# A change to a kernel

A Trainium2 kernel in raw Bass for eight cores. Each change is traced through the code before it is run; then its result is given, and at the end why.

## The inputs

From the reference program:

~~~python
kernel_name = 'mk_seq_preln_d1_jaxref_4096_1a0668'
def setup_inputs(seed: int = 0):
    np.random.seed(seed)
    _w = jnp.asarray
    def _L0_attn_setup():
        import jax, jax.numpy as jnp
        import numpy as np
        H = 4096
        D = H // 4
        key = jax.random.key(seed)
        k1, k2, k3, k4, k5 = jax.random.split(key, 5)
        x = jax.random.normal(k1, (4, 4096, H), dtype=jnp.float32)
        s_in = 1.0 / np.sqrt(H)
        Wqkv = jax.random.normal(k2, (H, 3 * D), dtype=jnp.float32) * s_in
        bqkv = jax.random.normal(k3, (3 * D,), dtype=jnp.float32) * 0.01
        Wo = jax.random.normal(k4, (D, H), dtype=jnp.float32) * (1.0 / np.sqrt(D))
        bo = jax.random.normal(k5, (H,), dtype=jnp.float32) * 0.01
        return {'x': x, 'Wqkv': Wqkv, 'bqkv': bqkv, 'Wo': Wo, 'bo': bo}
    _L0_attn_in = _L0_attn_setup()
    def _L0_ffn_setup():
        import jax, jax.numpy as jnp
        import numpy as np
        GROUP = 128
        def dequant(q, scales, zeros):
            out_dim, in_dim = q.shape
            g = in_dim // GROUP
            w = (q.astype(jnp.float32).reshape(out_dim, g, GROUP) - zeros[:, :, None]) * scales[:, :, None]
            return w.reshape(out_dim, in_dim)
        key = jax.random.key(seed)
        ks = jax.random.split(key, 10)
        H, I = (4096, 11008)
        B, S = (64, 1)
        inp = {'x': jax.random.normal(ks[0], (B, S, H), dtype=jnp.float32), 'gate_qweight': jax.random.randint(ks[1], (I, H), 0, 16, dtype=jnp.int32), 'gate_scales': jax.random.uniform(ks[2], (I, H // GROUP), dtype=jnp.float32) * 0.02, 'gate_zeros': jax.random.uniform(ks[3], (I, H // GROUP), dtype=jnp.float32) * 16.0, 'up_qweight': jax.random.randint(ks[4], (I, H), 0, 16, dtype=jnp.int32), 'up_scales': jax.random.uniform(ks[5], (I, H // GROUP), dtype=jnp.float32) * 0.02, 'up_zeros': jax.random.uniform(ks[6], (I, H // GROUP), dtype=jnp.float32) * 16.0, 'down_qweight': jax.random.randint(ks[7], (H, I), 0, 16, dtype=jnp.int32), 'down_scales': jax.random.uniform(ks[8], (H, I // GROUP), dtype=jnp.float32) * 0.02, 'down_zeros': jax.random.uniform(ks[9], (H, I // GROUP), dtype=jnp.float32) * 16.0}
        return inp
    _L0_ffn_in = _L0_ffn_setup()
    _d = {
        "L0_attn_x": _L0_attn_in["x"],
        "L0_attn_Wqkv": _L0_attn_in["Wqkv"],
        "L0_attn_bqkv": _L0_attn_in["bqkv"],
        "L0_attn_Wo": _L0_attn_in["Wo"],
        "L0_attn_bo": _L0_attn_in["bo"],
        "L0_ffn_gate_qweight": _L0_ffn_in["gate_qweight"],
        "L0_ffn_gate_scales": _L0_ffn_in["gate_scales"],
        "L0_ffn_gate_zeros": _L0_ffn_in["gate_zeros"],
        "L0_ffn_up_qweight": _L0_ffn_in["up_qweight"],
        "L0_ffn_up_scales": _L0_ffn_in["up_scales"],
        "L0_ffn_up_zeros": _L0_ffn_in["up_zeros"],
        "L0_ffn_down_qweight": _L0_ffn_in["down_qweight"],
        "L0_ffn_down_scales": _L0_ffn_in["down_scales"],
        "L0_ffn_down_zeros": _L0_ffn_in["down_zeros"],
    }
    _x0 = _d["L0_attn_x"]
    _d["L0_attn_x"] = jax.random.normal(jax.random.fold_in(jax.random.key(seed), 1), (4, 2048, 4096), dtype=_x0.dtype)
    del _x0
    return _d
~~~

## The kernel

This version passes the check below. Parts that the changes do not touch are left out, as marked.

~~~python
import contextlib
import numpy as np
import ml_dtypes
import concourse.bass as bass
import concourse.mybir as mybir
from concourse.bass_utils import run_bass_kernel_spmd
F32 = mybir.dt.float32
BF16 = mybir.dt.bfloat16
U16 = mybir.dt.uint16
AF = mybir.ActivationFunctionType
ALU = mybir.AluOpType
AX = mybir.AxisListType
H = 4096
S = 2048
TOK = 1024
D = 1024
FI = 11008
NHC = H // 128
NDC = D // 128
NIC = FI // 128
EPS = 1e-5
QSCALE = 1.0 / 32.0
IKINDS = ((0, 64, 0, 2), (64, 16, 64, 8), (80, 4, 80, 32), (84, 2, 84, 64))
NM = NIC
NPR = NM // 2
U_A11, U_A12, U_A22, U_S1, U_S3, U_S2, U_S4 = range(7)
NSLOT = 11
def pos(k, m):
    if m == 0:
        return {"a0": 1, "b1": 2, "c3": 3, "a2": 4, "a4": 5, "a5": 7, "c6": 8}[k]
    if k == "a0":
        return 7 * m - 1
    n = 7 * m + {"c3": 2, "a2": 3, "b1": 4, "a4": 5, "a5": 7, "c6": 8}[k]
    return n - 1 if m == NM - 1 and k in ("a5", "c6") else n
READER = {U_A11: "a0", U_A12: "b1", U_A22: "c6", U_S1: "a4", U_S3: "c3", U_S2: "a2", U_S4: "a5"}
KCH = [(b, 8, 0) for b in range(0, 64, 8)] + [(64, 8, 1), (72, 8, 1), (80, 4, 2), (84, 2, 3)]
DST = [(jo, ci) for ci in range(12) for jo in range(4)] + [(jo, ci) for jo in range(4, NHC) for ci in range(12)]
DSZ = []
for _jo, _ci in DST:
    if (_jo, KCH[_ci][2]) not in DSZ:
        DSZ.append((_jo, KCH[_ci][2]))
DSZ_LAST = [max(x for x, (jo, ci) in enumerate(DST) if (jo, KCH[ci][2]) == s) for s in DSZ]
WSEQ = list(range(24)) + list(range(8, 24))
def qk_order(w, t):
    if w < 2:
        return 2 * t + w
    return 2 * w + t if w < 16 else 32 + 2 * (w - 24) + t
def build_nc():
    nc = bass.Bass("TRN2", target_bir_lowering=False)
    def dram(name, shape, dtype, kind):
        return nc.dram_tensor(name, shape, dtype, kind=kind).ap()
# ... lines 52 to 66 left out
    with contextlib.ExitStack() as ctx:
        def sem(name):
            return ctx.enter_context(nc.semaphore(name))
        def sems(name, n):
            return [sem(f"{name}{i}") for i in range(n)]
        base = [16512]
        def const(name, cols, dt, size):
            t = nc.alloc_sbuf_tensor_at(name, [128, cols], dt, offset=base[0])
            base[0] += (cols * size + 31) // 32 * 32
            return t
        s_ones = const("ones", 128, BF16, 2)
        s_id = const("ident_sb", 128, BF16, 2)
# ... lines 79 to 90 left out
        def at(name, kib, cols, dt):
            return nc.alloc_sbuf_tensor_at(name, [128, cols], dt, offset=org + int(kib * 1024))
        s_x = [at("x0", 16, 32 * 512, BF16), at("x1", 148, 32 * 512, BF16),
               at("x2", 64, 32 * 512, BF16), at("x3", 96, 32 * 512, BF16)]
# ... lines 95 to 110 left out
        s_r1q = [at(f"r1q{i}", 189.5 + i, 512, BF16) for i in range(4)]
        s_rr = [at(f"rr{i}", 193.5 + 2 * i, 512, F32) for i in range(4)]
        s_t2 = [at("l2t0", 32, 512, F32), at("l2t1", 96, 512, F32)]
        s_rs2 = [at("l2r0", 34, 512, F32), at("l2r1", 98, 512, F32)]
        s_mr2 = [at("l2m0", 36, 512, F32), at("l2m1", 100, 512, F32)]
        s_xh1 = at("xg_hi1", 201.5, 512, BF16)
        s_xf1 = at("xg_f1", 202.5, 512, F32)
        s_xh2 = at("xg_hi2", 204.5, 512, BF16)
        s_xfd = at("xg_fd", 193.5, 512, F32)
        s_xhd = at("xg_hid", 195.5, 512, BF16)
        s_b11, s_t3, s_b12, s_b21, s_t1, s_b22, s_t4 = (at(n, 16 * i, 16 * 512, BF16) for i, n in enumerate(
            ("b11", "t3", "b12", "b21", "t1", "b22", "t4")))
        s_tt2 = at("t2", 32, 16 * 512, BF16)
        s_wsl = [at(f"wsl{i}", 112 + 4 * i, 2048, BF16) for i in range(NSLOT)]
        s_a21 = at("a21", 156, 2048, BF16)
        s_stg = [at("stg0", 160, 4096, U16), at("stg1", 168, 4096, U16)]
        s_sz = [at(f"sz{i}", 176 + 2 * i, 512, F32) for i in range(2)]
        s_bf = at("b_f", 180, 256, F32)
        s_bh = at("b_h", 181, 256, BF16)
        s_bw = [at(f"b_w{i}", 181.5 + 0.5 * i, 256, BF16) for i in range(2)]
        s_xg1, s_xg2, s_xgd = (at(n, 182.5 + i, 512, BF16) for i, n in enumerate(("xg1", "xg2", "xgd")))
        s_s1 = [at(f"s1_{i}", 185.5 + 2 * i, 512, F32) for i in range(2)]
        s_s2 = at("s2", 189.5, 512, F32)
        s_s4 = at("s4", 191.5, 512, F32)
        s_sg11, s_sg12, s_sg21, s_sg22 = (at(f"sg{i}", 193.5 + 2 * i, 512, F32) for i in range(4))
        s_hao = at("hao", 201.5, 2 * TOK, BF16)
        s_ha = at("ha", 0, NIC * TOK, BF16)
        s_dsz = [at(f"dsz{i}", 172 + i, 256, F32) for i in range(6)]
        s_dst = [at(f"dstg{i}", 178 + 2 * i, 1024, U16) for i in range(3)]
        s_dtm = [at(f"dtmp{i}", 184 + 4 * i, 1024, F32) for i in range(2)]
        s_dwt = [at(f"dwt{i}", 192 + 2 * i, 1024, BF16) for i in range(4)]
        s_acc = [at(f"acc{i}", 200 + 2 * i, 512, F32) for i in range(2)]
        bk = [ctx.enter_context(nc.psum_tensor(f"bank{i}", [128, 512], F32)) for i in range(8)]
        ld_id, ld_grp, ld_bias, v_cst, a_bq = sem("ld_id"), sem("ld_grp"), sem("ld_bias"), sem("v_cst"), sem("a_bq")
        ld_x = [sems(f"ld_x{c}_", 4) for c in range(4)]
        ld_w, t_vu = sems("ld_w", 3), sem("t_vu")
        v_sq, t_s, a_ln, v_ln, v_nm, v_xn = (sem("v_sq"), sem("t_s"), sem("a_ln"), sem("v_ln"),
                                             sem("v_nm"), sem("v_xn"))
        t_qk, a_qk, t_v, a_v = sem("t_qk"), sem("a_qk"), sem("t_v"), sem("a_v")
        t_sc, v_mx, v_nmx, a_x, v_rs, v_ri = (sem("t_sc"), sem("v_mx"), sem("v_nmx"), sem("a_x"),
                                              sem("v_rs"), sem("v_ri"))
        t_t, a_t, v_t, t_pv, a_o, t_ot, v_ot = (sem("t_t"), sem("a_t"), sem("v_t"), sem("t_pv"),
                                                sem("a_o"), sem("t_ot"), sem("v_ot"))
        ld_wo, ld_xo, t_d, v_r1, st_r1 = sems("ld_wo", 8), sems("ld_xo", 4), sem("t_d"), sem("v_r1"), sems("st_r1", 4)
        a_rb, t_st, a_l2, v_l2 = sem("a_rb"), sem("t_st"), sem("a_l2"), sem("v_l2")
        ld_rr, v_m2, v_n2 = sems("ld_rr", 4), sem("v_m2"), sem("v_n2")
        ld_stg, ld_sz, v_w, v_b, t_p = sems("ld_stg", 2), sems("ld_sz", 2), sem("v_w"), sem("v_b"), sem("t_p")
        a_s, v_c, a_g, v_h, st_ha = sem("a_s"), sem("v_c"), sem("a_g"), sem("v_h"), sem("st_ha")
        v_t2, t_xg, a_xg, v_xg = sem("v_t2"), sem("t_xg"), sem("a_xg"), sem("v_xg")
        ld_ha, ld_dsz, ld_dst = sems("ld_ha", 11), sems("ld_dsz", 6), sems("ld_dst", 3)
        v_ds, v_dd, t_dc, v_y = sem("v_ds"), sem("v_dd"), sem("t_dc"), sem("v_y")
        ld_acc, st_y = sems("ld_acc", 2), sems("st_y", 2)
        def wslot(m, u):
            return s_wsl[(7 * m + u + 4) % NSLOT]
        def last_reader(m, u):
            if u >= 4:
                return pos(READER[u - 4], m - 1) if m >= 1 else 0
            return pos(READER[u + 3], m - 2) if m >= 2 else 0
        T_ALL = pos("c6", NM - 1)
        def dbank(jo, t):
            return bk[((6, 7), (0, 1), (2, 4), (3, 5))[jo % 4][t]]
        def prog_sync(e):
            e.dma_start(out=s_id[:], in_=d_id).then_inc(ld_id, 16)
            e.dma_start(out=s_grp[:], in_=d_grp).then_inc(ld_grp, 16)
            e.dma_start(out=s_msk[:], in_=d_msk).then_inc(ld_grp, 16)
            def load_weights(m):
                if m >= 2:
                    e.wait_ge(v_b, 3 * (m - 2) + 1)
                e.dma_start(out=s_sz[m % 2][:], in_=d_gusz[m // 2, m % 2]).then_inc(ld_sz[m % 2], 16)
                for i in range(2):
                    if m >= 1:
                        e.wait_ge(v_w, 8 * (m - 1) + (2 if i == 0 else 4))
                    e.dma_start(out=s_stg[i][:], in_=d_gu[2 * (m // 2) + i, m % 2]).then_inc(ld_stg[i], 16)
            def load_xo(n):
                t, j = n // NHC, n % NHC
                if n >= 4:
                    e.wait_ge(v_r1, n - 3)
                e.dma_start(out=s_xo[n % 4][:],
                            in_=d_x[t, j // 8, :, (j % 8) * 512:(j % 8 + 1) * 512]).then_inc(ld_xo[n % 4], 16)
            def load_rr(m):
                t, j = m // NHC, m % NHC
                e.wait_ge(st_r1[m % 4], 16 * (m // 4 + 1))
                if m >= 4:
                    e.wait_ge(v_n2, m - 3)
                e.dma_start(out=s_rr[m % 4][:],
                            in_=d_r1[:, j, t * 512:(t + 1) * 512]).then_inc(ld_rr[m % 4], 16)
            e.wait_ge(t_pv, 16)
            for n in range(4):
                load_xo(n)
            load_weights(0)
            for n in range(4, 2 * NHC):
                load_xo(n)
                if n == 24:
                    load_weights(1)
                if n >= 36:
                    load_rr(n - 36)
            for m in range(28, 2 * NHC):
                load_rr(m)
            for m in range(2, NM):
                load_weights(m)
            e.wait_ge(v_w, 8 * (NM - 1) + 4)
            e.wait_ge(v_b, 3 * NM)
            for x, (jo, ci) in enumerate(DST):
                b, n, kind = KCH[ci]
                z = DSZ.index((jo, kind))
                if x == min(y for y, (j2, c2) in enumerate(DST) if j2 == jo and KCH[c2][2] == kind):
                    if z >= 6:
                        e.wait_ge(v_dd, DSZ_LAST[z - 6] + 1)
                    e.dma_start(out=s_dsz[z % 6][:], in_=d_dsz[jo, :, kind * 256:(kind + 1) * 256]).then_inc(
                        ld_dsz[z % 6], 16)
                if x == 1:
                    e.wait_ge(t_p, T_ALL)
                if x >= 3:
                    e.wait_ge(v_ds, x - 2)
                e.dma_start(out=s_dst[x % 3][:, 0:n * 128],
                            in_=d_dq[jo, :, b * 128:(b + n) * 128]).then_inc(ld_dst[x % 3], 16)
        def prog_vector(e):
            e.memset(s_ones[:], 1.0).then_inc(v_cst, 1)
            e.memset(s_eps[:], EPS).then_inc(v_cst, 1)
            for c in range(4):
                s1, s2 = (bk[4], bk[5]) if c % 2 == 0 else (bk[6], bk[7])
                for j in range(NHC):
                    n = c * NHC + j
                    if j % 8 == 0:
                        e.wait_ge(ld_x[c][j // 8], 16)
                    if n >= 2:
                        e.wait_ge(t_s, n - 1)
                    xc = s_x[c][:, j * 512:(j + 1) * 512]
                    e.tensor_mul(out=s_xsq[n % 2][:], in0=xc, in1=xc).then_inc(v_sq, 1)
                e.wait_ge(a_ln, 2 * c + 1)
                e.scalar_tensor_tensor(out=s_st[:], in0=s2[:], scalar=1.0 / H, in1=s_st[:],
                                       op0=ALU.mult, op1=ALU.subtract).then_inc(v_ln, 1)
                e.wait_ge(a_ln, 2 * c + 2)
                e.reciprocal(out=s_st[:], in_=s_st[:]).then_inc(v_ln, 1)
# ... lines 245 to 259 left out
            def row_max(qt):
                for kc in range(4):
                    e.wait_ge(t_sc, 4 * qt + kc + 1)
                    e.reduce_max(out=s_mx[:, 4 * qt + kc: 4 * qt + kc + 1], in_=bk[kc][:],
                                 axis=AX.X).then_inc(v_mx, 1)
                e.wait_ge(v_mx, 4 * qt + 4)
                e.reduce_max(out=s_nm[:, qt:qt + 1], in_=s_mx[:, 4 * qt:4 * qt + 4],
                             axis=AX.X, negate=True).then_inc(v_nmx, 1)
            def row_sum(qt):
                e.wait_ge(a_x, 4 * qt + 4)
                e.reduce_sum(out=s_rs[:, qt:qt + 1], in_=s_sum[:, 4 * qt:4 * qt + 4],
                             axis=AX.X).then_inc(v_rs, 1)
                e.wait_ge(v_rs, qt + 1)
                e.reciprocal(out=s_ri[:, qt:qt + 1], in_=s_rs[:, qt:qt + 1]).then_inc(v_ri, 1)
            def ot_out(qt):
                e.wait_ge(t_ot, qt + 1)
                o3 = s_ot[qt // 4][:].rearrange("p (c t) -> p c t", c=8)[:, :, (qt % 4) * 128:(qt % 4 + 1) * 128]
                e.tensor_tensor(out=o3, in0=bk[4][:].bitcast(BF16).rearrange("p (c t) -> p c t", c=8),
                                in1=s_bqkv[:, 16:24].unsqueeze(2).to_broadcast([128, 8, 128]),
                                op=ALU.add).then_inc(v_ot, 1)
# ... lines 280 to 292 left out
            def deq(m, tile, half, out):
                e.scalar_tensor_tensor(
                    out=out[:].rearrange("p (k o) -> p k o", k=16),
                    in0=s_stg[tile][:, half * 2048:(half + 1) * 2048].rearrange("p (k o) -> p k o", k=16),
                    scalar=8.0,
                    in1=s_sz[m % 2][:, tile * 128:(tile + 1) * 128].unsqueeze(1).to_broadcast([128, 16, 128]),
                    op0=ALU.subtract, op1=ALU.mult).then_inc(v_w, 1)
            def slot_free(m, u):
                if last_reader(m, u) > 0:
                    e.wait_ge(t_p, last_reader(m, u))
            def make_a11(m):
                e.wait_ge(ld_sz[m % 2], 16 * (m // 2 + 1))
                e.wait_ge(ld_stg[0], 16 * (m + 1))
                slot_free(m, U_A11)
                if m >= 1:
                    e.wait_ge(v_w, 8 * m)
                deq(m, 0, 0, wslot(m, U_A11))
            def make_a12(m):
                slot_free(m, U_A12)
                deq(m, 0, 1, wslot(m, U_A12))
            def make_a21(m):
                e.wait_ge(ld_stg[1], 16 * (m + 1))
                deq(m, 1, 0, s_a21)
            def make_a22(m):
                slot_free(m, U_A22)
                deq(m, 1, 1, wslot(m, U_A22))
            def make_s1(m):
                slot_free(m, U_S1)
                e.wait_ge(v_w, 8 * m + 4)
                e.tensor_add(out=wslot(m, U_S1)[:], in0=s_a21[:], in1=wslot(m, U_A22)[:]).then_inc(v_w, 1)
            def make_s3(m):
                slot_free(m, U_S3)
                e.tensor_sub(out=wslot(m, U_S3)[:], in0=wslot(m, U_A11)[:], in1=s_a21[:]).then_inc(v_w, 1)
            def make_s2(m):
                slot_free(m, U_S2)
                e.wait_ge(v_w, 8 * m + 5)
                e.tensor_sub(out=wslot(m, U_S2)[:], in0=wslot(m, U_S1)[:], in1=wslot(m, U_A11)[:]).then_inc(v_w, 1)
            def make_s4(m):
                slot_free(m, U_S4)
                e.wait_ge(v_w, 8 * m + 7)
                e.tensor_sub(out=wslot(m, U_S4)[:], in0=wslot(m, U_A12)[:], in1=wslot(m, U_S2)[:]).then_inc(v_w, 1)
            def make_b(m):
                if m >= 1:
                    e.wait_ge(v_b, 3 * m)
                e.scalar_tensor_tensor(out=s_bf[:], in0=s_sz[m % 2][:, 256:512], scalar=8.0,
                                       in1=s_sz[m % 2][:, 0:256], op0=ALU.subtract, op1=ALU.mult).then_inc(v_b, 1)
                e.wait_ge(v_b, 3 * m + 1)
                e.tensor_copy(out=s_bh[:], in_=s_bf[:]).then_inc(v_b, 1)
                e.wait_ge(v_b, 3 * m + 2)
                if m >= 2:
                    e.wait_ge(t_p, pos("c6", m - 2))
                e.scalar_tensor_tensor(out=s_bw[m % 2][:], in0=s_bh[:], scalar=s_msk[:, 0:1], in1=s_bf[:],
                                       op0=ALU.mult, op1=ALU.add).then_inc(v_b, 1)
            def norm_mul(m):
                e.wait_ge(ld_rr[m % 4], 16 * (m // 4 + 1))
                rr = s_rr[m % 4][:]
                e.tensor_mul(out=rr, in0=rr, in1=s_rs2[m // NHC][:]).then_inc(v_m2, 1)
            def norm_sub(m):
                t, j = m // NHC, m % NHC
                e.wait_ge(v_m2, m + 1)
                xn = ((s_b11, s_b21), (s_b12, s_b22))[t][j // 16]
                e.tensor_sub(out=xn[:, (j % 16) * 512:(j % 16 + 1) * 512], in0=s_rr[m % 4][:],
                             in1=s_mr2[t][:]).then_inc(v_n2, 1)
            def ln2_stats(t):
                s1, s2 = bk[4 + t], bk[6 + t]
                e.wait_ge(a_l2, 2 * t + 1)
                e.scalar_tensor_tensor(out=s_t2[t][:], in0=s2[:], scalar=1.0 / H, in1=s_t2[t][:],
                                       op0=ALU.mult, op1=ALU.subtract).then_inc(v_l2, 1)
                e.wait_ge(a_l2, 2 * t + 2)
                e.reciprocal(out=s_rs2[t][:], in_=s_t2[t][:]).then_inc(v_l2, 1)
                e.wait_ge(v_l2, 3 * t + 2)
                e.scalar_tensor_tensor(out=s_mr2[t][:], in0=s1[:], scalar=1.0 / H, in1=s_rs2[t][:],
                                       op0=ALU.mult, op1=ALU.mult).then_inc(v_l2, 1)
                e.wait_ge(v_l2, 3 * t + 3)
            e.wait_ge(v_ot, 8)
            for n in range(2 * NHC):
                j = n % NHC
                e.wait_ge(t_d, n + 1)
                e.wait_ge(ld_xo[n % 4], 16 * (n // 4 + 1))
                if n >= 4:
                    e.wait_ge(st_r1[n % 4], 16 * (n // 4))
                    e.wait_ge(a_rb, 2 * (n - 4) + 2)
                e.scalar_tensor_tensor(out=s_r1c[n % 4][:], in0=bk[n % 4][:], scalar=s_bo[:, j:j + 1],
                                       in1=s_xo[n % 4][:], op0=ALU.add, op1=ALU.add).then_inc(v_r1, 1)
                if n == 6:
                    e.wait_ge(ld_grp, 32)
                    make_a11(0)
                if n == 8:
                    make_a12(0)
                if n == 10:
                    make_a21(0)
                if n == 12:
                    make_a22(0)
                if n == 14:
                    make_s1(0)
                if n == 16:
                    make_s3(0)
                if n == 18:
                    make_s2(0)
                if n == 20:
                    make_s4(0)
                if n == 22:
                    make_b(0)
                if n == 35:
                    ln2_stats(0)
                if n >= 36:
                    norm_mul(n - 36)
                    if n >= 37:
                        norm_sub(n - 37)
            for m in range(28, NHC):
                norm_mul(m)
                norm_sub(m - 1)
            norm_sub(NHC - 1)
            ln2_stats(1)
            e.wait_ge(v_n2, NHC)
            for m in range(NHC, 2 * NHC):
                norm_mul(m)
                if m > NHC:
                    norm_sub(m - 1)
                if m == NHC + 12:
                    e.wait_ge(a_xg, 2)
                    e.scalar_tensor_tensor(out=s_xg1[:], in0=s_xh1[:], scalar=s_msk[:, 1:2], in1=bk[6][:],
                                           op0=ALU.mult, op1=ALU.add).then_inc(v_xg, 1)
            norm_sub(2 * NHC - 1)
            for i in range(4):
                e.wait_ge(st_r1[i], 16 * 16)
            e.wait_ge(a_rb, 4 * NHC)
            e.wait_ge(v_n2, 2 * NHC)
            for i in range(2):
                w = slice(i * 4096, (i + 1) * 4096)
                e.tensor_sub(out=s_t3[:, w], in0=s_b22[:, w], in1=s_b12[:, w]).then_inc(v_t2, 1)
            for i in range(2):
                w = slice(i * 4096, (i + 1) * 4096)
                e.tensor_sub(out=s_t1[:, w], in0=s_b12[:, w], in1=s_b11[:, w]).then_inc(v_t2, 1)
            e.wait_ge(a_xg, 3)
            e.scalar_tensor_tensor(out=s_xg2[:], in0=s_xh2[:], scalar=s_msk[:, 1:2], in1=bk[7][:],
                                   op0=ALU.mult, op1=ALU.add).then_inc(v_xg, 1)
            e.tensor_tensor(out=s_xfd[:], in0=s_xf1[:], in1=bk[7][:], op=ALU.subtract).then_inc(v_xg, 1)
            e.wait_ge(v_t2, 4)
            for i in range(2):
                w = slice(i * 4096, (i + 1) * 4096)
                e.tensor_sub(out=s_tt2[:, w], in0=s_b22[:, w], in1=s_t1[:, w]).then_inc(v_t2, 1)
            e.wait_ge(v_xg, 3)
            e.tensor_copy(out=s_xhd[:], in_=s_xfd[:]).then_inc(v_xg, 1)
            e.wait_ge(v_t2, 6)
            for i in range(2):
                w = slice(i * 4096, (i + 1) * 4096)
                e.tensor_sub(out=s_t4[:, w], in0=s_b21[:, w], in1=s_tt2[:, w]).then_inc(v_t2, 1)
            e.wait_ge(v_xg, 4)
            e.scalar_tensor_tensor(out=s_xgd[:], in0=s_xhd[:], scalar=s_msk[:, 1:2], in1=s_xfd[:],
                                   op0=ALU.mult, op1=ALU.add).then_inc(v_xg, 1)
            def add_c11(m):
                e.wait_ge(t_p, pos("b1", m))
                e.wait_ge(a_s, 3 * m + 1)
                e.tensor_tensor(out=s_s1[m % 2][:], in0=bk[3 * (m % 2) + 1][:], in1=s_s1[m % 2][:],
                                op=ALU.add).then_inc(v_c, 1)
            def add_c22(m):
                e.wait_ge(t_p, pos("c3", m))
                e.wait_ge(a_s, 3 * m + 3)
                e.tensor_tensor(out=s_s4[:], in0=bk[3 * (m % 2) + 2][:], in1=s_s4[:], op=ALU.add).then_inc(v_c, 1)
            def add_c21(m):
                e.wait_ge(t_p, pos("c6", m))
                e.wait_ge(a_s, 3 * m + 2)
                e.tensor_tensor(out=s_s2[:], in0=bk[3 * (m % 2) + 2][:], in1=s_s2[:], op=ALU.add).then_inc(v_c, 1)
            def gated(pr, i, up, sg, a):
                e.wait_ge(a_g, 4 * pr + a)
                if pr >= 1 and a == 1:
                    e.wait_ge(st_ha, 16 * pr)
                e.tensor_tensor(out=s_hao[:, i * 512:(i + 1) * 512], in0=up[:], in1=sg[:],
                                op=ALU.mult).then_inc(v_h, 1)
            for m in range(NM + 1):
                if 1 <= m < NM:
                    make_s4(m)
                if m >= 1:
                    add_c21(m - 1)
                    if m % 2 == 0:
                        e.wait_ge(v_c, 3 * m)
                        gated((m - 1) // 2, 2, s_s2, s_sg21, 4)
# ... lines 471 to 507 left out
            def down_mul(x):
                jo, ci = DST[x]
                b, n, kind = KCH[ci]
                z = DSZ.index((jo, kind))
                if x >= 4:
                    e.wait_ge(t_dc, x - 3)
                e.wait_ge(v_ds, x + 1)
                e.tensor_tensor(
                    out=s_dwt[x % 4][:, 0:n * 128].rearrange("p (k o) -> p k o", k=n),
                    in0=s_dtm[x % 2][:, 0:n * 128].rearrange("p (k o) -> p k o", k=n),
                    in1=s_dsz[z % 6][:, 0:128].unsqueeze(1).to_broadcast([128, n, 128]),
                    op=ALU.mult).then_inc(v_dd, 1)
            def down_out(jo):
                for t in range(2):
                    n = 2 * jo + t
                    e.wait_ge(t_dc, DST.index((jo, 11)) + 1)
                    e.wait_ge(ld_acc[n % 2], 16 * (n // 2 + 1))
                    e.tensor_tensor(out=s_acc[n % 2][:], in0=dbank(jo, t)[:], in1=s_acc[n % 2][:],
                                    op=ALU.add).then_inc(v_y, 1)
            e.wait_ge(v_h, 4 * NPR)
            for x in range(len(DST)):
                down_sub(x)
                if x >= 1:
                    down_mul(x - 1)
                if x >= 4 and DST[x - 4][1] == 11:
                    down_out(DST[x - 4][0])
            down_mul(len(DST) - 1)
# ... lines 535 to 537 left out
        def prog_scalar(e):
# ... lines 539 to 543 left out
            def ln_root(c):
                s1 = bk[4] if c % 2 == 0 else bk[6]
                e.wait_ge(t_s, NHC * (c + 1))
                if c >= 1:
                    e.wait_ge(v_ln, 4 * c)
                e.activation(out=s_st[:], in_=s1[:], func=AF.Square, bias=0.0, scale=1.0 / H).then_inc(a_ln, 1)
                e.wait_ge(v_ln, 4 * c + 1)
                e.activation(out=s_st[:], in_=s_st[:], func=AF.Sqrt, bias=s_eps[:, 0:1],
                             scale=1.0).then_inc(a_ln, 1)
            def qk_out(w, t):
                u = WSEQ[w]
                half = 0 if w < 24 else 1
                b = bk[(w % 2) * 2 + t]
                e.wait_ge(t_qk, qk_order(w, t) + 1)
                if u < 8:
                    e.activation(out=s_q[:, u * TOK + t * 512: u * TOK + (t + 1) * 512], in_=b[:],
                                 func=AF.Identity, bias=s_bq[:, u:u + 1], scale=QSCALE).then_inc(a_qk, 1)
                else:
                    e.activation(out=s_k[half][:, (u - 8) * TOK + t * 512: (u - 8) * TOK + (t + 1) * 512],
                                 in_=b[:], func=AF.Identity, bias=s_bqkv[:, u:u + 1],
                                 scale=1.0).then_inc(a_qk, 1)
            def v_out(half):
                for fh in range(2):
                    for t in range(8):
                        e.wait_ge(t_v, 16 * half + 8 * fh + t + 1)
                        e.activation(out=s_v[half][:, t * D + fh * 512: t * D + (fh + 1) * 512], in_=bk[t][:],
                                     func=AF.Identity, bias=0.0, scale=1.0).then_inc(a_v, 1)
# ... lines 571 to 588 left out
            def exps(qt):
                e.wait_ge(v_nmx, qt + 1)
                if qt >= 2:
                    e.wait_ge(t_t, 2 * qt - 2)
                for kc in range(4):
                    e.activation(out=s_p[qt % 2][:, kc * 512:(kc + 1) * 512], in_=bk[kc][:], func=AF.Exp,
                                 bias=s_nm[:, qt:qt + 1], scale=1.0,
                                 accum_out=s_sum[:, 4 * qt + kc: 4 * qt + kc + 1]).then_inc(a_x, 1)
# ... lines 597 to 612 left out
            def ln2_root(t):
                e.wait_ge(t_st, 2 * NHC * (t + 1))
                e.wait_ge(t_d, NHC * (t + 1))
                e.activation(out=s_t2[t][:], in_=bk[4 + t][:], func=AF.Square, bias=0.0,
                             scale=1.0 / H).then_inc(a_l2, 1)
                e.wait_ge(v_l2, 3 * t + 1)
                e.activation(out=s_t2[t][:], in_=s_t2[t][:], func=AF.Sqrt, bias=s_eps[:, 0:1],
                             scale=1.0).then_inc(a_l2, 1)
# ... lines 621 to 634 left out
            def hold_s1(m):
                pr = m // 2
                e.wait_ge(t_p, pos("a0", m))
                if m >= 2:
                    e.wait_ge(a_g if m % 2 == 0 else v_h, 4 * (pr - 1) + 1)
                e.activation(out=s_s1[m % 2][:], in_=bk[3 * (m % 2)][:], func=AF.Identity, bias=0.0,
                             scale=1.0).then_inc(a_s, 1)
            def hold_s2(m):
                e.wait_ge(t_p, pos("a2", m))
                if m >= 1:
                    e.wait_ge(a_g if m % 2 == 1 else v_h, 4 * ((m - 1) // 2) + 4)
                e.activation(out=s_s2[:], in_=bk[3 * (m % 2)][:], func=AF.Identity, bias=0.0,
                             scale=1.0).then_inc(a_s, 1)
            def hold_s4(m):
                e.wait_ge(t_p, pos("a4", m))
                if m >= 1:
                    e.wait_ge(a_g if m % 2 == 1 else v_h, 4 * ((m - 1) // 2) + 2)
                e.activation(out=s_s4[:], in_=bk[3 * (m % 2)][:], func=AF.Identity, bias=0.0,
                             scale=1.0).then_inc(a_s, 1)
            def silu(pr, sg, gate, a):
                if pr >= 1:
                    e.wait_ge(v_h, 4 * (pr - 1) + a)
                e.activation(out=sg[:], in_=gate[:], func=AF.Silu, bias=0.0, scale=1.0).then_inc(a_g, 1)
# ... lines 658 to 676 left out
        def prog_tensor(e):
            e.wait_ge(v_cst, 2)
            def ln_sums(c, j0, j1):
                s1, s2 = (bk[4], bk[5]) if c % 2 == 0 else (bk[6], bk[7])
                if c >= 2 and j0 == 0:
                    e.wait_ge(v_ln, 4 * (c - 1))
                for j in range(j0, j1):
                    if j % 8 == 0:
                        e.wait_ge(ld_x[c][j // 8], 16)
                    e.matmul(out=s1[:], lhsT=s_ones[:], rhs=s_x[c][:, j * 512:(j + 1) * 512],
                             start=(j == 0), stop=(j == NHC - 1))
                    e.wait_ge(v_sq, c * NHC + j + 1)
                    e.matmul(out=s2[:], lhsT=s_ones[:], rhs=s_xsq[j % 2][:],
                             start=(j == 0), stop=(j == NHC - 1)).then_inc(t_s, 1)
            def qk_group(w, t):
                c = t if w < 24 else 2 + t
                if t == 0 or w < 2:
                    e.wait_ge(ld_w[w % 3], 16 * (w // 3 + 1))
# ... lines 695 to 705 left out
            def v_units(w0):
                half = 0 if w0 == 16 else 1
                for w in range(w0, w0 + 8):
                    fh, jq = (w - w0) // 4, (w - w0) % 4
                    e.wait_ge(ld_w[w % 3], 16 * (w // 3 + 1))
                    for t in range(8):
                        if jq == 0:
                            if fh == 1:
                                e.wait_ge(a_v, 16 * half + t + 1)
                            elif t < 4:
                                e.wait_ge(a_qk, 32 if half == 0 else 48)
                            elif half == 0:
                                e.wait_ge(v_ln, 16)
                            else:
                                e.wait_ge(a_v, 8 + t + 1)
                        xc = s_x[2 * half + t // 4]
# ... lines 722 to 750 left out
            def scores(qt, kc):
                if qt == 0:
                    e.wait_ge(a_v, 24 + kc + 1)
                    e.wait_ge(a_qk, 48)
                else:
                    e.wait_ge(a_x, 4 * (qt - 1) + kc + 1)
                for dc in range(NDC):
                    last = e.matmul(out=bk[kc][:],
                                    lhsT=s_q[:, dc * TOK + qt * 128: dc * TOK + (qt + 1) * 128],
                                    rhs=s_k[kc // 2][:, dc * TOK + (kc % 2) * 512: dc * TOK + (kc % 2 + 1) * 512],
                                    start=(dc == 0), stop=(dc == NDC - 1))
                last.then_inc(t_sc, 1)
            def p_transposes(qt, half):
# ... lines 764 to 768 left out
                elif qt == 1:
                    e.wait_ge(a_t, 1)
                else:
                    e.wait_ge(v_ot, qt - 1)
                for jj in range(8):
# ... lines 774 to 777 left out
            def o_transposes(qt):
                e.wait_ge(a_o, 2 * qt + 2)
                e.wait_ge(a_t, min(qt + 2, 8))
                for dt in range(NDC):
                    last = e.transpose(out=bk[4][:].bitcast(BF16)[:, dt * 128:(dt + 1) * 128],
                                       in_=s_o[qt % 2][:, dt * 128:(dt + 1) * 128], identity=s_id[:])
                last.then_inc(t_ot, 1)
            def weighted_sum(qt):
                e.wait_ge(a_t, qt + 1)
                e.wait_ge(v_t, qt + 1)
                for dh in range(2):
                    if qt >= 1:
                        e.wait_ge(a_o, 2 * (qt - 1) + dh + 1)
                    for kt in range(16):
                        last = e.matmul(out=bk[6 + dh][:],
                                        lhsT=s_pt[qt % 2][:, kt * 128:(kt + 1) * 128],
                                        rhs=s_v[kt // 8][:, (kt % 8) * D + dh * 512: (kt % 8) * D + (dh + 1) * 512],
                                        start=(kt == 0), stop=(kt == 15))
                    last.then_inc(t_pv, 1)
            for kc in range(4):
                scores(0, kc)
            for qt in range(8):
                if qt + 1 < 8:
                    scores(qt + 1, 0)
                    scores(qt + 1, 1)
                p_transposes(qt, 0)
                p_transposes(qt, 1)
                if qt + 1 < 8:
                    scores(qt + 1, 2)
                    scores(qt + 1, 3)
                if qt >= 1:
                    o_transposes(qt - 1)
                weighted_sum(qt)
            e.wait_ge(v_ot, 7)
            o_transposes(7)
            def ln2_sums(n):
                t, j = n // NHC, n % NHC
                e.wait_ge(a_rb, 2 * n + 1)
                e.matmul(out=bk[4 + t][:], lhsT=s_ones[:], rhs=s_r1b[n % 4][:],
                         start=(j == 0), stop=(j == NHC - 1)).then_inc(t_st, 1)
                e.wait_ge(a_rb, 2 * n + 2)
                e.matmul(out=bk[6 + t][:], lhsT=s_ones[:], rhs=s_r1q[n % 4][:],
                         start=(j == 0), stop=(j == NHC - 1)).then_inc(t_st, 1)
            e.wait_ge(a_x, 32)
            e.wait_ge(a_o, 16)
            e.wait_ge(v_ot, 8)
            for n in range(2 * NHC):
                t, j = n // NHC, n % NHC
                if t == 0 and j % 4 == 0:
                    e.wait_ge(ld_wo[j // 4], 16)
                if n >= 4:
                    e.wait_ge(v_r1, n - 3)
                for dc in range(NDC):
                    last = e.matmul(out=bk[n % 4][:],
                                    lhsT=s_wo[:, (j * NDC + dc) * 128:(j * NDC + dc + 1) * 128],
                                    rhs=s_ot[t][:, dc * 512:(dc + 1) * 512],
                                    start=(dc == 0), stop=(dc == NDC - 1))
                last.then_inc(t_d, 1)
                if n >= 2:
                    ln2_sums(n - 2)
            ln2_sums(2 * NHC - 2)
            ln2_sums(2 * NHC - 1)
            def group_sums(t, b1, b2, bank):
                for j in range(NHC):
                    if t == 1:
                        e.wait_ge(v_n2, NHC + j + 1)
                    x = (b1, b2)[j // 16]
                    last = e.matmul(out=bank[:], lhsT=s_grp[:], rhs=x[:, (j % 16) * 512:(j % 16 + 1) * 512],
                                    start=(j == 0), stop=(j == NHC - 1))
                last.then_inc(t_xg, 1)
            def product(bank, m, u, b, start):
                for j in range(16):
                    last = e.matmul(out=bank[:], lhsT=wslot(m, u)[:, j * 128:(j + 1) * 128],
                                    rhs=b[:, j * 512:(j + 1) * 512], start=(start and j == 0), stop=(j == 15),
                                    skip_group_check=not start)
                return last
            def zeros(bank, m, tile, xg):
                return e.matmul(out=bank[:], lhsT=s_bw[m % 2][:, tile * 128:(tile + 1) * 128], rhs=xg[:],
                                start=False, stop=True, skip_group_check=True)
            def read_by(m, a):
                e.wait_ge(a_g if m % 2 == 0 else v_h, 4 * (m // 2 - 1) + a)
            def a0(m):
                e.wait_ge(v_w, 8 * m + 1)
                if m >= 2:
                    read_by(m, 3)
                product(bk[3 * (m % 2)], m, U_A11, s_b11, True).then_inc(t_p, 1)
            def b1(m):
                e.wait_ge(v_w, 8 * m + 2)
                e.wait_ge(v_b, 3 * m + 3)
                if m >= 2:
                    e.wait_ge(v_c, 3 * (m - 2) + 1)
                product(bk[3 * (m % 2) + 1], m, U_A12, s_b21, True)
                if m == 0:
                    e.wait_ge(v_xg, 1)
                zeros(bk[3 * (m % 2) + 1], m, 0, s_xg1).then_inc(t_p, 1)
            def c3(m):
                e.wait_ge(v_w, 8 * m + 6)
                e.wait_ge(v_b, 3 * m + 3)
                if m >= 2:
                    e.wait_ge(v_c, 3 * (m - 2) + 3)
                product(bk[3 * (m % 2) + 2], m, U_S3, s_t3, True)
                if m == 0:
                    e.wait_ge(v_xg, 2)
                zeros(bk[3 * (m % 2) + 2], m, 1, s_xg2).then_inc(t_p, 1)
            def a2(m):
                e.wait_ge(v_w, 8 * m + 7)
                e.wait_ge(a_s, 3 * m + 1)
                product(bk[3 * (m % 2)], m, U_S2, s_tt2, False).then_inc(t_p, 1)
            def a4(m):
                e.wait_ge(a_s, 3 * m + 2)
                product(bk[3 * (m % 2)], m, U_S1, s_t1, False).then_inc(t_p, 1)
            def a5(m):
                e.wait_ge(v_w, 8 * m + 8)
                e.wait_ge(a_s, 3 * m + 3)
                product(bk[3 * (m % 2)], m, U_S4, s_b22, False)
                zeros(bk[3 * (m % 2)], m, 0, s_xg2).then_inc(t_p, 1)
            def c6(m):
                e.wait_ge(v_c, 3 * m + 2)
                product(bk[3 * (m % 2) + 2], m, U_A22, s_t4, False)
                if m == 0:
                    e.wait_ge(v_xg, 5)
                zeros(bk[3 * (m % 2) + 2], m, 1, s_xgd).then_inc(t_p, 1)
            e.wait_ge(v_n2, NHC)
            e.wait_ge(v_l2, 3)
            e.wait_ge(ld_grp, 32)
            group_sums(0, s_b11, s_b21, bk[6])
            e.wait_ge(v_r1, 2 * NHC)
            a0(0)
            e.wait_ge(v_l2, 6)
            group_sums(1, s_b12, s_b22, bk[7])
            b1(0)
            e.wait_ge(v_t2, 2)
# ... lines 910 to 926 left out
            for x, (jo, ci) in enumerate(DST):
                b, n, kind = KCH[ci]
                e.wait_ge(v_dd, x + 1)
                if jo == 0:
                    e.wait_ge(ld_ha[ci if ci < 11 else 10], 16)
                if jo >= 4 and ci == 0:
                    e.wait_ge(v_y, 2 * (jo - 4) + 2)
                for t in range(2):
# ... lines 935 to 938 left out
                last.then_inc(t_dc, 1)
        def prog_gpsimd(e):
            e.dma_start(out=s_bqkv[:], in_=d_bqkv).then_inc(ld_bias, 16)
            e.dma_start(out=s_bo[:], in_=d_bo).then_inc(ld_bias, 16)
            def load_x(c, i):
                e.dma_start(out=s_x[c][:, i * 4096:(i + 1) * 4096], in_=d_x[c, i]).then_inc(ld_x[c][i], 16)
            def unit_done(w):
                if w < 16 or 24 <= w < 32:
                    e.wait_ge(t_qk, qk_order(w, 1) + 1)
                else:
                    n = w - 16 if w < 24 else w - 24
                    if n % 4 == 3:
                        e.wait_ge(t_v, 8 * (n // 4) + 8)
                    else:
                        e.wait_ge(t_vu, 3 * (n // 4) + n % 4 + 1)
            def load_w(w):
                if w >= 3:
                    unit_done(w - 3)
                e.dma_start(out=s_w[w % 3][:], in_=d_wqkv[WSEQ[w]]).then_inc(ld_w[w % 3], 16)
            for i in range(4):
                load_x(0, i)
            load_w(0)
            load_w(1)
            for i in range(4):
                load_x(1, i)
            load_w(2)
            load_x(2, 0)
            load_x(2, 1)
            load_w(3)
            load_x(2, 2)
            load_w(4)
            load_x(2, 3)
            load_w(5)
            load_w(6)
            load_x(3, 0)
            load_w(7)
            load_x(3, 1)
            load_w(8)
            load_x(3, 2)
            load_w(9)
            load_x(3, 3)
            for w in range(10, 40):
                load_w(w)
            unit_done(39)
            for jg in range(8):
                e.dma_start(out=s_wo[:, jg * 4096:(jg + 1) * 4096], in_=d_wo[jg]).then_inc(ld_wo[jg], 16)
            for n in range(2 * NHC):
                t, j = n // NHC, n % NHC
                e.wait_ge(v_r1, n + 1)
                e.dma_start(out=d_r1[:, j, t * 512:(t + 1) * 512], in_=s_r1c[n % 4][:]).then_inc(st_r1[n % 4], 16)
            def store_ha(pr):
                e.wait_ge(v_h, 4 * pr + 4)
                e.dma_start(out=d_ha[:, 2 * pr:2 * pr + 2, :],
                            in_=s_hao[:].rearrange("p (k t) -> p k t", k=2)).then_inc(st_ha, 16)
            def load_ha(i):
                n = min(8, NIC - 8 * i)
                e.dma_start(out=s_ha[:, 8 * i * TOK:(8 * i + n) * TOK].rearrange("p (k t) -> p k t", k=n),
                            in_=d_ha[:, 8 * i:8 * i + n, :]).then_inc(ld_ha[i], 16)
            for pr in range(NPR - 1):
                store_ha(pr)
            e.wait_ge(st_ha, 16 * (NPR - 1))
            for i, k in enumerate(("a0", "c3", "a2", "b1", "a4", "a5", "c6")):
                e.wait_ge(t_p, pos(k, NM - 1))
                load_ha(i)
            store_ha(NPR - 1)
            for i in range(7, 10):
                load_ha(i)
            e.wait_ge(st_ha, 16 * NPR)
            load_ha(10)
            for i in range(4):
                e.wait_ge(st_r1[i], 16 * 16)
            def load_acc(n):
                if n >= 2:
                    e.wait_ge(st_y[n % 2], 16 * (n // 2))
                e.dma_start(out=s_acc[n % 2][:],
                            in_=d_r1[:, n // 2, (n % 2) * 512:(n % 2 + 1) * 512]).then_inc(ld_acc[n % 2], 16)
            load_acc(0)
            load_acc(1)
            for n in range(2 * NHC):
                e.wait_ge(v_y, n + 1)
                e.dma_start(out=d_y[:, n // 2, (n % 2) * 512:(n % 2 + 1) * 512],
                            in_=s_acc[n % 2][:]).then_inc(st_y[n % 2], 16)
                if n >= 1 and n + 1 < 2 * NHC:
                    load_acc(n + 1)
            for i in range(2):
                e.wait_ge(st_y[i], 16 * NHC)
        with nc.Block() as block:
            block.sync(prog_sync)
            block.vector(prog_vector)
            block.scalar(prog_scalar)
            block.tensor(prog_tensor)
            block.gpsimd(prog_gpsimd)
    return nc
def _lowu16(a):
    a = np.ascontiguousarray(np.asarray(a, dtype="<i4"))
    return np.ascontiguousarray(a.view(np.uint16)[:, 0::2])
def _i_order():
    p = np.arange(128)
    rows = []
    for j0, nj, g0, r in IKINDS:
        for j in range(nj):
            rows.append((g0 + p // r) * 128 + j * r + p % r)
    return np.concatenate(rows)
def _prep_inputs(inputs):
    c_ = np.ascontiguousarray
# ... lines 1044 to 1047 left out
    def hp(a):
        r = a.shape[1:]
        a = a.reshape(32, 32, 4, -1).transpose(2, 0, 1, 3)
        return a.reshape(128, 32, *r)
    wq = hp(np.asarray(inputs["L0_attn_Wqkv"], dtype=np.float32))
    units = [wq[:, :, u * 128:(u + 1) * 128].reshape(128, 4096) for u in range(16)]
# ... lines 1054 to 1058 left out
    def gate_up(a):
        a = _lowu16(a)[order].reshape(NIC, 128, 32, 32, 4)
        return a.transpose(0, 4, 2, 3, 1).reshape(NIC, 128, 4096)
    def per_row(a):
        a = np.asarray(a, dtype=np.float32)[order].reshape(NIC, 128, 32)
        return np.tile(a.swapaxes(1, 2), (1, 4, 1)).reshape(NPR, 2, 128, 128)
# ... lines 1065 to 1101 left out
    for c in range(8):
# ... lines 1103 to 1108 left out
        in_maps.append(m)
    return in_maps
def kernel(**inputs):
    in_maps = _prep_inputs(inputs)
    nc = build_nc()
    res = run_bass_kernel_spmd(nc, in_maps, core_ids=list(range(8)))
    out = np.empty((4, 2048, 4096), dtype=np.float32)
    for c in range(8):
        b, hh = c // 2, c % 2
        y = np.asarray(res.results[c]["y"], dtype=np.float32)
        y = y.reshape(4, 32, 32, TOK).transpose(3, 1, 2, 0).reshape(TOK, H)
        out[b, hh * TOK:(hh + 1) * TOK, :] = y
    return out
~~~

## The check

Each version is built for the chip and then run in the instruction-level simulator with its race detector on. The run must end, and the outputs must be finite and agree with the reference within bounds. A version can fail by a data race, a semaphore race, a deadlock, NaN or inf, wrong values, a read of memory that it has not written, or a refusal by the build. The simulator fills memory that was never written with NaN and refuses most reads of bytes that still belong to an earlier tile.

## Change 1, to the kernel above

~~~diff
--- before.py
+++ after.py
@@ -167,6 +167,15 @@
                 return pos(READER[u - 4], m - 1) if m >= 1 else 0
             return pos(READER[u + 3], m - 2) if m >= 2 else 0
         T_ALL = pos("c6", NM - 1)
+        p_m2, p_n2 = sem("p_m2"), sem("p_n2")
+        def by_pool(m):
+            return m >= NHC and m % 3 == 1
+        def normed(e, m):
+            n = sum(by_pool(k) for k in range(m + 1))
+            if by_pool(m):
+                e.wait_ge(p_n2, n)
+            else:
+                e.wait_ge(v_n2, m + 1 - n)
         def dbank(jo, t):
             return bk[((6, 7), (0, 1), (2, 4), (3, 5))[jo % 4][t]]
         def prog_sync(e):
@@ -191,7 +200,7 @@
                 t, j = m // NHC, m % NHC
                 e.wait_ge(st_r1[m % 4], 16 * (m // 4 + 1))
                 if m >= 4:
-                    e.wait_ge(v_n2, m - 3)
+                    normed(e, m - 4)
                 e.dma_start(out=s_rr[m % 4][:],
                             in_=d_r1[:, j, t * 512:(t + 1) * 512]).then_inc(ld_rr[m % 4], 16)
             e.wait_ge(t_pv, 16)
@@ -349,7 +358,7 @@
                 e.tensor_mul(out=rr, in0=rr, in1=s_rs2[m // NHC][:]).then_inc(v_m2, 1)
             def norm_sub(m):
                 t, j = m // NHC, m % NHC
-                e.wait_ge(v_m2, m + 1)
+                e.wait_ge(v_m2, m + 1 - sum(by_pool(k) for k in range(m + 1)))
                 xn = ((s_b11, s_b21), (s_b12, s_b22))[t][j // 16]
                 e.tensor_sub(out=xn[:, (j % 16) * 512:(j % 16 + 1) * 512], in0=s_rr[m % 4][:],
                              in1=s_mr2[t][:]).then_inc(v_n2, 1)
@@ -406,18 +415,18 @@
             ln2_stats(1)
             e.wait_ge(v_n2, NHC)
             for m in range(NHC, 2 * NHC):
-                norm_mul(m)
-                if m > NHC:
-                    norm_sub(m - 1)
+                if not by_pool(m):
+                    norm_mul(m)
+                    norm_sub(m)
                 if m == NHC + 12:
                     e.wait_ge(a_xg, 2)
                     e.scalar_tensor_tensor(out=s_xg1[:], in0=s_xh1[:], scalar=s_msk[:, 1:2], in1=bk[6][:],
                                            op0=ALU.mult, op1=ALU.add).then_inc(v_xg, 1)
-            norm_sub(2 * NHC - 1)
             for i in range(4):
                 e.wait_ge(st_r1[i], 16 * 16)
             e.wait_ge(a_rb, 4 * NHC)
-            e.wait_ge(v_n2, 2 * NHC)
+            normed(e, 2 * NHC - 1)
+            e.wait_ge(p_n2, sum(by_pool(k) for k in range(2 * NHC)))
             for i in range(2):
                 w = slice(i * 4096, (i + 1) * 4096)
                 e.tensor_sub(out=s_t3[:, w], in0=s_b22[:, w], in1=s_b12[:, w]).then_inc(v_t2, 1)
@@ -840,7 +849,7 @@
             def group_sums(t, b1, b2, bank):
                 for j in range(NHC):
                     if t == 1:
-                        e.wait_ge(v_n2, NHC + j + 1)
+                        normed(e, NHC + j)
                     x = (b1, b2)[j // 16]
                     last = e.matmul(out=bank[:], lhsT=s_grp[:], rhs=x[:, (j % 16) * 512:(j % 16 + 1) * 512],
                                     start=(j == 0), stop=(j == NHC - 1))
@@ -986,6 +995,17 @@
                 t, j = n // NHC, n % NHC
                 e.wait_ge(v_r1, n + 1)
                 e.dma_start(out=d_r1[:, j, t * 512:(t + 1) * 512], in_=s_r1c[n % 4][:]).then_inc(st_r1[n % 4], 16)
+            e.wait_ge(v_l2, 6)
+            e.wait_ge(v_n2, NHC)
+            for m in range(NHC, 2 * NHC):
+                if by_pool(m):
+                    j = m % NHC
+                    k = sum(by_pool(i) for i in range(m + 1))
+                    e.wait_ge(ld_rr[m % 4], 16 * (m // 4 + 1))
+                    e.tensor_mul(out=s_rr[m % 4][:], in0=s_rr[m % 4][:], in1=s_rs2[1][:]).then_inc(p_m2, 1)
+                    e.wait_ge(p_m2, k)
+                    e.tensor_sub(out=(s_b12, s_b22)[j // 16][:, (j % 16) * 512:(j % 16 + 1) * 512],
+                                 in0=s_rr[m % 4][:], in1=s_mr2[1][:]).then_inc(p_n2, 1)
             def store_ha(pr):
                 e.wait_ge(v_h, 4 * pr + 4)
                 e.dma_start(out=d_ha[:, 2 * pr:2 * pr + 2, :],
~~~

### Trace

1. The hunks in order.
 - New semaphores `p_m2` and `p_n2`, with helpers `by_pool(m)` and `normed(e, m)`.
 - `load_rr`: its slot-free wait becomes `normed(e, m - 4)`, on `s_rr[m % 4]`.
 - `norm_sub`: its `v_m2` threshold subtracts the pool count.
 - Vector, second half: `norm_mul`/`norm_sub` run back to back for non-pool m; the trailing `norm_sub(2 * NHC - 1)` goes; the final wait becomes `normed(e, 63)` plus `p_n2`.
 - `group_sums` with t == 1 waits by `normed`.
 - GpSimd, after the `d_r1` stores: ten multiply/subtract pairs on `s_rr`, `s_rs2[1]` and `s_mr2[1]`, into `s_b12`/`s_b22`.

2. Which m go to GpSimd? m >= 32 with m % 3 == 1 gives 34, 37, 40, 43, 46, 49, 52, 55, 58 and 61, ten in all. Vector keeps 22 of the second half. Final values are `v_m2` = `v_n2` = 32 + 22 = 54 and `p_m2` = `p_n2` = 10.

3. Does `normed` name the right completions? For m < 32, n = 0 and it waits `v_n2` >= m + 1, as before. For m = 32 it waits 33. For m = 34, n = 1 and it waits `p_n2` >= 1. For m = 35 it waits `v_n2` >= 35; Vector has then done 32 plus m = 32, 33 and 35, which is 35. For m = 49, n = 6 and it waits `p_n2` >= 6, the sixth pool entry. For m = 63 it waits `v_n2` >= 54. Both counters rise in m order within their engine, so every threshold matches.

4. `norm_sub` waits `v_m2` >= m + 1 - n. For m = 35 this is 35, the multiply just issued. The first half leaves `v_m2` at 32 after `norm_mul(31)`. The read-after-write on Vector is therefore held by a semaphore, as the Trainium skill's Vector page requires when one operation follows another.

5. Can a load overwrite an `s_rr` slot still in use? `load_rr(38)` targets slot 2 and waits `normed(34)`, `p_n2` >= 1, which the GpSimd subtract of slot 2 posts. That subtract follows `e.wait_ge(p_m2, k)`, so the in-place multiply is finished too. `load_rr(37)` waits `normed(33)`, `v_n2` >= 34, from Vector. The last, `load_rr(63)`, waits `normed(59)`: n = 9 and `v_n2` >= 51, the count after Vector's m = 59. The slot is free each time.

6. Does the consumer see the right load? For m = 34 GpSimd waits `ld_rr[2]` >= 16 * 9 = 144; loads 2, 6, ..., 34 on that slot are nine. The tenth is not issued until `p_n2` reaches 1, so no later DMA can fill the count. For m = 61, `ld_rr[1]` >= 256, and loads 1, 5, ..., 61 are sixteen. This rules out the two-DMAs-on-one-semaphore trap that the Trainium skill's DMA page describes.

7. GpSimd read-after-write. The Trainium skill's GPSIMD page says consecutive Pool instructions are no barrier between its cores. Here the subtract sits behind `e.wait_ge(p_m2, k)`, with k = 1 for m = 34 and 10 for m = 61. Operands are SBUF only, `s_rr`, `s_rs2` and `s_mr2` in F32, output BF16, all [128, 512]. No PSUM bank is touched.

8. Are `s_rs2[1]` and `s_mr2[1]` written first? `ln2_stats(1)` brings `v_l2` to 6 with the `s_mr2[1]` write, and GpSimd waits `v_l2` >= 6.

9. Overlap question: `s_b12` at 32 KiB covers `l2t0` (32), `l2r0` (34) and `l2m0` (36). GpSimd's first write, m = 34, takes bytes 34 to 35 KiB, over `l2r0`. Its last readers are the first-half multiplies, all before `v_n2` = 32, and GpSimd waits `v_n2` >= NHC. For `l2m0` (m = 37 writes 37 to 38 KiB) the readers are the first-half subtracts, covered by the same count.

10. Older contents under `s_b12`/`s_b22` have partly unprinted names. `v_l2` = 6 follows `a_l2` = 4, which follows `t_d` >= 64 and `t_st` >= 128 on ScalarE, so the output projection and the statistics matmuls are over. The tensor queue had waited `a_rb` up to 128 by then. The `st_r1` knowledge comes with each `ld_rr` wait through SyncE. GpSimd thus starts no earlier than Vector did on these bytes.

11. Later reuse. `s_t4` at 96 KiB overlaps `l2t1`, `l2r1` and `l2m1`, which GpSimd reads; `s_xfd` (193.5) is `s_rr[0]` and `s_xhd` (195.5) lies in `s_rr[1]`, last touched by GpSimd at m = 61. Vector waits `normed(e, 63)` and `p_n2` >= 10 before all of these writes and before `s_t3` and `s_t1` read `s_b12`/`s_b22`. `s_tt2`, on the bytes of `s_b12`, is written after `a_xg` >= 3; the ScalarE lines that post it are left out and unchanged. The reads of `s_b12` by `s_t3`/`s_t1` are closed by `v_t2` >= 4.

12. `group_sums(1)` reads slice j after `normed(32 + j)`: j = 2 waits `p_n2` >= 1, j = 17 (m = 49) waits 6, j = 31 waits `v_n2` >= 54. Each slice is waited for on the counter of its own writer.

13. Is there a cycle? GpSimd reaches the new block after all 64 stores, which need only `v_r1`. It then needs `v_l2` = 6, `v_n2` = 32 and the loads. SyncE's `load_rr(34)` needs `normed(30)`; `load_rr(38)` needs pool 34, whose load came earlier. Vector m = 38 waits `load_rr(38)`, hence pool 34, which needs nothing from Vector beyond the first half and `ln2_stats(1)`. Vector's `a_xg` >= 2 at m = 44 comes from group work started after `v_n2` = 32; those ScalarE lines are left out. `store_ha` later on the GpSimd queue waits `v_h`, which only follows Vector's `p_n2` wait. Every dependence points to a smaller m.

14. Removed trailing subtract: m = 63 is non-pool, so the loop does it. Semaphores: the printed declarations total 120, and 122 is below the 256 on the core, of which some are reserved. No SBUF is added.

15. The riskiest new access is GpSimd writing `s_b12` over the first-half statistics, closed by `e.wait_ge(v_n2, NHC)`; next is reuse of `s_rr`, closed by `normed(e, m - 4)`. An unprinted waiter on an old `v_n2` total would matter, but no printed line shows one. The forecast is that the version passes.

Verdict before the run: it passes the check (chance of passing: 88 in 100).

### Result

The version passed the check. It also gave the right result on a Trainium2 chip.

## Why change 1 passed

A near version failed with a data race:

~~~text
RaceCondition: Single-core race (core 0)
READ(b22_118) without proper synchronization with prior op WRITE(b22_118) which is Pool instruction #154, but this READ is only synchronized with Pool instructions through #152.
Prior Instruction I-34323 :  PL TensorTensor out=[dt.bfloat16@b22_118_set+6656:[[8192, 128], [1, 512]]] in=[dt.float32@rr1_99_set:[[512, 128], [1, 512]], dt.float32@l2m1_107_set:[[512, 128], [1, 512]]] op=AluOpType.subtract  update:S[p_n2]++1
[cut]
~~~

From that version to this one:

~~~diff
--- before.py
+++ after.py
@@ -427,5 +427,5 @@
             e.wait_ge(a_rb, 4 * NHC)
             normed(e, 2 * NHC - 1)
-            normed(e, 2 * NHC - 2)
+            e.wait_ge(p_n2, sum(by_pool(k) for k in range(2 * NHC)))
             for i in range(2):
                 w = slice(i * 4096, (i + 1) * 4096)
~~~

The place most likely to break is Vector's first read of `s_b12` and `s_b22`, in the `s_t3` subtraction. Two engines now write those tiles, each with its own counter, and here `v_n2` alone does not cover the last GpSimd slice.

Ten slices are written on GpSimd, the last being m = 61. `normed(e, 2 * NHC - 1)` names m = 63, which is not a pool slice, so it waits only for `v_n2` >= 54. The line that keeps it right is `e.wait_ge(p_n2, sum(by_pool(k) for k in range(2 * NHC)))`, which waits for 10.

The near version had `normed(e, 2 * NHC - 2)` there. m = 62 is also a Vector slice (62 % 3 is 2), so that wait was `v_n2` >= 53 and added nothing.

Its message blames Pool #154, a subtract into `b22` at +6656, which is 13 × 512. That is j = 29, m = 61, with `rr1` and 61 % 4 = 1. The sync reached only #152, likely the m = 58 subtract: Vector's m = 62 waits its load, and `load_rr(62)` waits `normed(58)`, `p_n2` >= 9. Nothing covered the tenth slice.

The deciding rule, from the code and the message, is that no wait on `v_n2` orders the last GpSimd subtract, because no Vector slice waits for it. Slot reuse is held by `normed(e, m - 4)`, and GpSimd's own read-after-write by `e.wait_ge(p_m2, k)`.

The trace in hindsight. Step 11 decided it, with "`p_n2` >= 10" before `s_t3` and `s_t1` read the tiles; steps 2 and 3 supply the ten and the 54. Step 15 ranks the write over the first-half statistics first, while the near run failed at the step 11 read.

Step 11 is false in "`l2t1`, `l2r1` and `l2m1`, which GpSimd reads": GpSimd reads only `s_rs2[1]` and `s_mr2[1]`, that is `l2r1` and `l2m1`.

Step 10 leaned on left-out tile declarations, and steps 11 and 13 on left-out ScalarE lines. The pass settles for the checker the doubt in step 15 about an unprinted waiter on the old `v_n2` total. The chip run gave the right result.

To carry over. When part of a loop moves to another engine with its own counter, check that a wait for the whole result names the last increment of each counter. A helper that picks the counter by index covers the writer of that index, and of the other engine's work only what that writer had waited for.
